# Splitting the routed-row scatter semaphores into three parts and adding clock-warming matmuls between attention, routing and the expert loop

A Trainium2 kernel in raw Bass, reviewed for correctness before it was run.

## The reference

~~~python
import numpy as np
import jax
import jax.numpy as jnp
def _softmax(x, axis=-1):
    return jax.nn.softmax(x, axis=axis)
def _gelu(x):
    return jax.nn.gelu(x, approximate=True)
def _silu(x):
    return jax.nn.silu(x)
def _sigmoid(x):
    return jax.nn.sigmoid(x)
def _layernorm(x, axis=-1, eps=1e-05):
    m = jnp.mean(x, axis=axis, keepdims=True)
    v = jnp.var(x, axis=axis, keepdims=True)
    return (x - m) / jnp.sqrt(v + eps)
def _scatter_add(tgt, idx, src, axis=0):
    return tgt.at[idx].add(src)
def _segment_sum(src, seg, n):
    return jax.ops.segment_sum(src, seg, n)
kernel_name = 'mk_flamingo_gated_d1_seqx_r8_808dc8'
def setup_inputs(seed: int=0):
    np.random.seed(seed)
    _w = jnp.asarray
    def _rec_inputs():
        import jax
        import jax.numpy as jnp
        _rk = jax.random.key(seed)
        x = 7.22e-05 + 1 * jax.random.normal(jax.random.fold_in(_rk, 1), (2, 512, 128), jnp.float32)
        _lenS = 512 - jax.random.randint(jax.random.fold_in(_rk, 7), (2,), 0, max(1, 512 // 4) + 1, jnp.int32)
        _lenS2 = 32 - jax.random.randint(jax.random.fold_in(_rk, 8), (2,), 0, max(1, 32 // 4) + 1, jnp.int32)
        _ctx_1024P = jax.random.normal(jax.random.fold_in(_rk, 11), (2, 16, 128), jnp.float32)
        _ctx_1024c = jax.random.dirichlet(jax.random.fold_in(_rk, 511), 0.3 * jnp.ones((16,), jnp.float32), (2, 32))
        _ctx_1024t = jnp.einsum('bsk,bkd->bsd', _ctx_1024c, _ctx_1024P)
        _ctx_1024t = _ctx_1024t * jax.lax.rsqrt(jnp.mean(jnp.square(_ctx_1024t)) + 1e-12) * 0.953939
        ctx_1024 = 4.13588e-05 + 0.999923 * (_ctx_1024t + 0.3 * jax.random.normal(jax.random.fold_in(_rk, 611), (2, 32, 128), jnp.float32))
        _g = jax.random.normal(jax.random.fold_in(_rk, 9001), (2, 1), jnp.float32)
        _g = jnp.sign(_g) * jnp.maximum(jnp.abs(_g), 1.0) + (_g == 0) * 1.0
        g_xattn = _g[0]
        g_ffn = _g[1]
        return (x, ctx_1024, g_xattn, g_ffn)
    x, ctx_1024, g_xattn, g_ffn = _rec_inputs()
    def _L0_xattn_setup():
        import jax, jax.numpy as jnp
        import numpy as np
        EMBED = 128
        HEADS = 16
        HEAD_DIM = EMBED // HEADS
        key = jax.random.key(seed)
        ks = jax.random.split(key, 10)
        B, N, M = (4, 256, 256)
        s = 1.0 / np.sqrt(EMBED)
        return {'xq': jax.random.normal(ks[0], (B, N, EMBED), jnp.float32), 'xk': jax.random.normal(ks[1], (B, M, EMBED), jnp.float32), 'xv': jax.random.normal(ks[2], (B, M, EMBED), jnp.float32), 'Wq': jax.random.normal(ks[3], (EMBED, EMBED), jnp.float32) * s, 'bq': jnp.zeros((EMBED,), jnp.float32), 'Wk': jax.random.normal(ks[4], (EMBED, EMBED), jnp.float32) * s, 'bk': jnp.zeros((EMBED,), jnp.float32), 'Wv': jax.random.normal(ks[5], (EMBED, EMBED), jnp.float32) * s, 'bv': jnp.zeros((EMBED,), jnp.float32), 'Wo': jax.random.normal(ks[6], (EMBED, EMBED), jnp.float32) * s}
    _L0_xattn_all = _L0_xattn_setup()
    _L0_xattn_in = {k: v for k, v in _L0_xattn_all.items() if k in ('Wq', 'bq', 'Wk', 'bk', 'Wv', 'bv', 'Wo')}
    del _L0_xattn_all
    def _L0_ffn_setup():
        import jax, jax.numpy as jnp
        import numpy as np
        HIDDEN = 128
        INTER = 512
        N_EXPERTS = 8
        TOP_K = 2
        INIT_STD = 0.02
        key = jax.random.key(seed)
        ks = jax.random.split(key, 6)
        x = jax.random.normal(ks[0], (2, 128, HIDDEN), dtype=jnp.float32)
        Wg = jax.random.normal(ks[1], (N_EXPERTS, HIDDEN), dtype=jnp.float32) * INIT_STD
        W1 = jax.random.normal(ks[2], (N_EXPERTS, HIDDEN, INTER), dtype=jnp.float32) * INIT_STD
        b1 = jnp.zeros((N_EXPERTS, INTER), dtype=jnp.float32)
        W2 = jax.random.normal(ks[3], (N_EXPERTS, INTER, HIDDEN), dtype=jnp.float32) * INIT_STD
        b2 = jnp.zeros((N_EXPERTS, HIDDEN), dtype=jnp.float32)
        return {'x': x, 'Wg': Wg, 'W1': W1, 'b1': b1, 'W2': W2, 'b2': b2}
    _L0_ffn_all = _L0_ffn_setup()
    _L0_ffn_in = {k: v for k, v in _L0_ffn_all.items() if k in ('Wg', 'W1', 'b1', 'W2', 'b2')}
    del _L0_ffn_all
    return {'x': x, 'ctx_1024': ctx_1024, 'g_xattn': g_xattn, 'g_ffn': g_ffn, 'L0_xattn_Wq': _L0_xattn_in['Wq'], 'L0_xattn_bq': _L0_xattn_in['bq'], 'L0_xattn_Wk': _L0_xattn_in['Wk'], 'L0_xattn_bk': _L0_xattn_in['bk'], 'L0_xattn_Wv': _L0_xattn_in['Wv'], 'L0_xattn_bv': _L0_xattn_in['bv'], 'L0_xattn_Wo': _L0_xattn_in['Wo'], 'L0_ffn_Wg': _L0_ffn_in['Wg'], 'L0_ffn_W1': _L0_ffn_in['W1'], 'L0_ffn_b1': _L0_ffn_in['b1'], 'L0_ffn_W2': _L0_ffn_in['W2'], 'L0_ffn_b2': _L0_ffn_in['b2']}
def reference(x, ctx_1024, g_xattn, g_ffn, L0_xattn_Wq, L0_xattn_bq, L0_xattn_Wk, L0_xattn_bk, L0_xattn_Wv, L0_xattn_bv, L0_xattn_Wo, L0_ffn_Wg, L0_ffn_W1, L0_ffn_b1, L0_ffn_W2, L0_ffn_b2):
    import jax
    import jax.numpy as jnp
    def _L0_xattn_ref(xq, xk, xv, Wq, bq, Wk, bk, Wv, bv, Wo):
        import jax, jax.numpy as jnp
        import numpy as np
        EMBED = 128
        HEADS = 16
        HEAD_DIM = EMBED // HEADS
        B, N, _ = xq.shape
        M = xk.shape[1]
        scale = HEAD_DIM ** (-0.5)
        q = (xq @ Wq.T + bq).reshape(B, N, HEADS, HEAD_DIM).transpose(0, 2, 1, 3)
        k = (xk @ Wk.T + bk).reshape(B, M, HEADS, HEAD_DIM).transpose(0, 2, 1, 3)
        v = (xv @ Wv.T + bv).reshape(B, M, HEADS, HEAD_DIM).transpose(0, 2, 1, 3)
        scores = jnp.einsum('bhnd,bhmd->bhnm', q, k) * scale
        weights = jax.nn.softmax(scores, axis=-1)
        out = jnp.einsum('bhnm,bhmd->bhnd', weights, v)
        out = out.transpose(0, 2, 1, 3).reshape(B, N, EMBED)
        return out @ Wo.T
    def _L0_ffn_ref(x, Wg, W1, b1, W2, b2):
        import jax, jax.numpy as jnp
        import numpy as np
        HIDDEN = 128
        INTER = 512
        N_EXPERTS = 8
        TOP_K = 2
        INIT_STD = 0.02
        orig_shape = x.shape
        xt = x.reshape(-1, HIDDEN)
        T = xt.shape[0]
        logits = xt @ Wg.T
        topk_logits, topk_idx = jax.lax.top_k(logits, TOP_K)
        w = jax.nn.softmax(topk_logits, axis=-1)
        rows = jnp.arange(T)[:, None]
        gates = jnp.zeros((T, N_EXPERTS), xt.dtype).at[rows, topk_idx].add(w)
        h = jnp.einsum('th,ehi->tei', xt, W1) + b1
        h = jax.nn.gelu(h, approximate=False)
        o = jnp.einsum('tei,eih->teh', h, W2) + b2
        y = jnp.einsum('te,teh->th', gates, o)
        return y.reshape(orig_shape)
    x = x + jnp.tanh(g_xattn[0]) * _L0_xattn_ref(_layernorm(x, axis=-1), ctx_1024, ctx_1024, L0_xattn_Wq, L0_xattn_bq, L0_xattn_Wk, L0_xattn_bk, L0_xattn_Wv, L0_xattn_bv, L0_xattn_Wo)
    x = x + jnp.tanh(g_ffn[0]) * _L0_ffn_ref(_layernorm(x, axis=-1), L0_ffn_Wg, L0_ffn_W1, L0_ffn_b1, L0_ffn_W2, L0_ffn_b2)
    return x
_drawn_inputs = setup_inputs
def setup_inputs(seed=0):
    import zlib
    import numpy as np
    out = dict(_drawn_inputs(seed))
    spreads = {'L0_xattn_bq': (0.0, 0.347),
     'L0_xattn_bk': (0.0, 0.8),
     'L0_xattn_bv': (0.0, 0.1),
     'L0_ffn_b1': (0.0, 0.562),
     'L0_ffn_b2': (0.0, 0.1)}
    factors = {}
    for name, (base, spread) in spreads.items():
        noise = np.random.default_rng([zlib.crc32(name.encode()), seed]).standard_normal(out[name].shape)
        drawn = base * np.exp(spread * noise) if base else spread * noise
        out[name] = jnp.asarray(drawn.astype(out[name].dtype))
    for name, factor in factors.items():
        out[name] = (out[name] * factor).astype(out[name].dtype)
    return out
~~~

## The kernel before

This version passed the check below.

Parts that the change does not touch are left out, as marked.

~~~python
from contextlib import ExitStack
import concourse.bass as bass
from concourse import mybir
ALU = mybir.AluOpType
ACT = mybir.ActivationFunctionType
AX = mybir.AxisListType
F32 = mybir.dt.float32
F16 = mybir.dt.float16
I32 = mybir.dt.int32
U32 = mybir.dt.uint32
BF16 = mybir.dt.bfloat16
LN_EPS = 1e-5
K_SCALE = 16.0
P_LOG_SCALE = 5.545177444479562
O_SCALE = 16.0
WO_SCALE = 16.0
W_SCALE = 256.0
H_SCALE = 16.0
B2_SCALE = 256.0
def gated_block(nc, x, ctx_in, g_xattn, g_ffn, Wq, bq, Wk, bk, Wv, bv, Wo, Wg, W1, b1, W2, b2, out):
    B, N, D = x.shape
    M = ctx_in.shape[1]
    H = 16
    HD = D // H
    E, _, I = W1.shape
    P = 128
    T = N // P
    G = H * M // P
    HG = H // G
    C = I // P
    VC = HG * HD + HG
    BIAS_ROWS = 33
    MAX_ROWS = 32 + H
    K2 = 2
    SPARE = (B * N * K2 - E) // P
    NB = E + SPARE
    RING = 7
    CAP = B * N
    CHUNKS = CAP // P
    RW = D + 2
    ID_AT, GATE_AT = D, D + 1
    ON_DVE = (4, 5, 6, 7)
    ON_POOL = (0, 1, 2, 3)
    W1_HI, W1_LO, W2_HI, W2_LO, B2_AT, B1_AT = 0, I, 2 * I, 3 * I, 4 * I, 4 * I + D
    WR = B1_AT + 2 * C
    B2_ROWS = 33
    assert (B, N, D, M, E, I) == (2, 512, 128, 32, 8, 512)
    R_WG, R_B1, R_ALL = 0, E, E + E * C
    C_SMALL = 2 * D
    assert NB * P >= B * N * K2 and SPARE == 15 and CHUNKS == 8
    with ExitStack() as stack:
        def sb(name, shape, dt):
            return stack.enter_context(nc.sbuf_tensor(name, shape, dt))
        def sem(name):
            return stack.enter_context(nc.semaphore(name))
        bank = [stack.enter_context(nc.psum_tensor(f"bank{i}", [P, 512], F32)) for i in range(8)]
        ones = sb("ones", [P, P], F32)
        ident = sb("ident", [P, P], F32)
        ident_b = sb("ident_b", [P, P], BF16)
        ones33 = sb("ones33", [BIAS_ROWS, P], F16)
        head_mask = sb("head_mask", [P, H], F32)
        group_mask = sb("group_mask", [P, G, HG], F32)
        neg_sel = sb("neg_sel", [MAX_ROWS, G, HG, M], BF16)
        expert_no = sb("expert_no", [P, E], F32)
        ident_h = sb("ident_h", [P, P], F16)
        before = sb("before", [P, P], F16)
        ones_h = sb("ones_h", [P, P], F16)
# ... lines 68 to 122 left out
        zT = k_bd[:, :, :, :].rearrange("p b h m -> p b (h m)")
        rows = sb("rows", [P, B, T, K2, RW], U32)
        rows_h, rows_f, rows_i = (rows[:, :, :, :, :].bitcast(dt) for dt in (F16, F32, I32))
        logits = sb("logits", [P, B, T, E], F32)
        top8 = sb("top8", [P, B, T, E], F32)
        top8_at = sb("top8_at", [P, B, T, E], U32)
        pick = sb("pick", [P, B, T, K2, E], F16)
        chosen = sb("chosen", [P, B, T + 1, E], F16)
        chosen_n = sb("chosen_n", [P, T // 2, E], F16)
        gap = sb("gap", [P, B, T], F32)
        th = sb("th", [P, B, T], F32)
        picked = sb("picked", [P, T, K2, E], F32)
        inside = sb("inside", [P, T, K2], F32)
        slot = sb("slot", [P, B, T, K2], U32)
        fuller = sb("fuller", [1, E, CHUNKS - 1], F32)
        spares = sb("spares", [1, E], F32)
# ... lines 139 to 159 left out
        h_hi, h_lo = h_hl[:, 0], h_hl[:, 1]
        taken = [p_hi[:, b].rearrange("p g n -> p (g n)").bitcast(F32).rearrange("p (k t d) -> p k t d", t=T, k=K2)
                 for b in range(B)]
        o_blk = raw2[:, :, :].rearrange("p e i -> p (e i)")[:, 0:NB * D].rearrange("p (n d) -> p n d", n=NB)
# ... lines 164 to 166 left out
        sent = nc.dram_tensor("sent", [E * CAP, RW], U32).ap()
        made = nc.dram_tensor("made", [K2 * CAP + 4 * P, D], F32).ap()
# ... lines 169 to 178 left out
            sem(n) for n in ("wkT_ps", "ctxT_ps", "bq33_ps", "turned_ps", "kT_ps", "v_ps", "g_ps"))
        ident_done, head_mask_done, sel33_done, ones33_done, warm_done, cleared_early = (
            sem(n) for n in ("ident_done", "head_mask_done", "sel33_done", "ones33_done", "warm_done",
                             "cleared_early"))
        wkT_done, ctxT_done, ctxT4_done, bq33_done, turned_done, tanh_done = (
            sem(n) for n in ("wkT_done", "ctxT_done", "ctxT4_done", "bq33_done", "turned_done", "tanh_done"))
        kbd_done, kq_ps, bias_row_ps, bias_col_ps = (
            sem(n) for n in ("kbd_done", "kq_ps", "bias_row_ps", "bias_col_ps"))
        kq_hi_done, kq_lo_done, bias_hi_done, bias_lo_done, bias_col_done, v_done = (
            sem(n) for n in ("kq_hi_done", "kq_lo_done", "bias_hi_done", "bias_lo_done", "bias_col_done",
                             "v_done"))
        v32_done, v_step, sums_done = sem("v32_done"), sem("v_step"), sem("sums_done")
        wo32_done, wo_hi_done, wo_lo_done = sem("wo32_done"), sem("wo_hi_done"), sem("wo_lo_done")
        dve_step = sem("dve_step")
        xln_done, xT_ps, x_hi_done, x_lo_done = (sem(n) for n in ("xln_done", "xT_ps", "x_hi_done", "x_lo_done"))
        var_done, rstd_done = sem("var_done"), sem("rstd_done")
        scores_ps, max_done, max_split, maxT_ps, maxT_done = (
            sem(n) for n in ("scores_ps", "max_done", "max_split", "maxT_ps", "maxT_done"))
        scoresT_ps, exp_done, p_hi_done, p_hi_dve, p_lo_done = (
            sem(n) for n in ("scoresT_ps", "exp_done", "p_hi_done", "p_hi_dve", "p_lo_done"))
        pv_ps, o_done, oT_ps, o_hi_done, o_lo_done, attn_ps = (
            sem(n) for n in ("pv_ps", "o_done", "oT_ps", "o_hi_done", "o_lo_done", "attn_ps"))
        zln_done, zT_ps, zT_dve, zT_act, rows_done = (
            sem(n) for n in ("zln_done", "zT_ps", "zT_dve", "zT_act", "rows_done"))
        logits_ps, pick_done, counted, gap_done, th_done, rank_ps, slot_done, spare_done = (
            sem(n) for n in ("logits_ps", "pick_done", "counted", "gap_done", "th_done", "rank_ps", "slot_done", "spare_done"))
        b2_hi_done, b2_done, b1_done = sem("b2_hi_done"), sem("b2_done"), sem("b1_done")
        cleared, zeros_done, no_token, rows_twice, weighed = (
            sem(n) for n in ("cleared", "zeros_done", "no_token", "rows_twice", "weighed"))
        scattered = [sem(f"scattered{b}") for b in range(B)]
        z_got = [sem(f"z_got{m}") for m in range((NB + 1) // 2)]
        spare_loaded = [sem(f"spare_loaded{j}") for j in range(RING)]
        put = sem("put")
        back = [[sem(f"back{b}_{k}") for k in range(K2)] for b in range(B)]
        w_hi_act, w_split, w_split_dve = sem("w_hi_act"), sem("w_split"), sem("w_split_dve")
        turn_ps, turn_done, up_ps, gelu_done, hi_done, lo_done, down_ps, o_kept = (
            sem(n) for n in ("turn_ps", "turn_done", "up_ps", "gelu_done", "hi_done", "lo_done", "down_ps", "o_kept"))
        out_done = sem("out_done")
        tok = x.rearrange("b (p t) d -> p b t d", t=T)
        out_tok = out.rearrange("b (p t) d -> p b t d", t=T)
        wkT_bank = bank[3][:, 0:D]
        turned_bank = bank[5][:, 0:C_SMALL + R_ALL]
        ctxT_bank = bank[1][:, 0:B * M]
        bq33_bank = bank[6][:, 0:BIAS_ROWS]
        kT_bank = bank[2][:, 0:B * M]
        g_bank = bank[5][:, C_SMALL + R_ALL:C_SMALL + R_ALL + 2]
        bias_col_bank = [bank[5], bank[7]]
        v_bank = bank[0][:, 0:B * D].rearrange("p (b d) -> p b d", b=B)
        kq_bank = [bank[4], bank[7]]
        bias_row_bank = [bank[6], bank[1]]
        xT_bank = [bank[0], bank[1]]
        scores_bank = [bank[2], bank[3]]
        scoresT_bank = [bank[4], bank[5]]
        maxT_bank = [bank[5], bank[7]]
        half_bank = [bank[0], bank[1]]
        zT_bank = [[bank[2], bank[3]], half_bank]
        route_bank = bank[6]
        up_bank = [bank[2], bank[3], bank[7]]
        turn_bank = [bank[4], bank[0]]
        down_bank = [bank[5], bank[1]]
        TURNS = [tuple(range(j, min(j + 2, NB))) for j in range(0, NB, 2)]
        P_HI_DVE = [(0, 0), (0, 2)]
        HALVES = [slice(0, N // 2), slice(N // 2, N)]
        block = stack.enter_context(nc.Block())
        @block.sync
        def _(sp):
# ... lines 245 to 258 left out
                sp.dma_start(raw1[:, e, :], W1[e]).then_inc(ld_w[e], 16)
                sp.dma_start(raw2[:, e, :].rearrange("p (c d) -> p c d", c=C),
                             W2[e].rearrange("(c p) d -> p c d", p=P)).then_inc(ld_w[e], 16)
            sp.wait_ge(b2_cleared, 1)
            for r in (0, 32):
                sp.dma_start(b2_sb[r:r + 1, :, :], b2.rearrange("(a e) d -> a e d", a=1)).then_inc(ld_b2, 16)
            sp.wait_ge(no_token, 1)
            sp.dma_start(sent.rearrange("(p j r) c -> p j (r c)", p=P, r=4),
                         z_rows[:, 0:4, :].rearrange("p r c -> p (r c)").unsqueeze(1).to_broadcast(
                             [P, E * CAP // (4 * P), 4 * RW])).then_inc(cleared, 16)
            def spare(j):
                sp.wait_ge(spare_done, 1)
                return sp.value_load(spare_v[0:1, j:j + 1], min_val=0, max_val=E * CHUNKS - 1)
            def load_spare(j, v):
                if j == 0:
                    sp.wait_ge(b2_done, 1)
                    sp.wait_ge(b1_done, 1)
                    sp.wait_ge(w_split, 2 * len(ON_POOL))
                    sp.wait_ge(w_split_dve, 2 * len(ON_DVE))
                if j >= RING:
                    sp.wait_ge(down_ps, E + j - RING + 1)
                sp.dma_start(spare_raw[:, (j % RING) * WR // 2:(j % RING + 1) * WR // 2],
                             wall[:, bass.ds((v // CHUNKS) * (WR // 2), WR // 2)]).then_inc(spare_loaded[j % RING], 16)
            def spare_rows(j, v):
                sp.dma_start(z_rows[:, E + j, :], sent[bass.ds(v * P, P), :]).then_inc(z_got[(E + j) // 2], 16)
            first = []
            for j in range(RING):
                first.append(spare(j))
                load_spare(j, first[j])
            for b in range(B):
                sp.wait_ge(scattered[b], 16 * T * K2)
            for j in range(RING):
                spare_rows(j, first[j])
            for j in range(RING, SPARE):
                v = spare(j)
                spare_rows(j, v)
                load_spare(j, v)
            sp.wait_ge(put, 16 * NB)
            for b in range(B):
                sp.dma_start(taken[b][:, 0], made[b * N:(b + 1) * N, :].rearrange("(p t) d -> p t d", t=T)
                             ).then_inc(back[b][0], 16)
            sp.wait_ge(out_done, 1)
            sp.dma_start(out_tok[:, 0], out_sb[:, 0]).then_inc(stored, 16)
            sp.wait_ge(out_done, 3)
            sp.dma_start(out_tok[:, 1, T // 2:T], out_sb[:, 1, T // 2:T]).then_inc(stored, 16)
            sp.wait_ge(stored, 16 * 3)
        @block.gpsimd
        def _(pool):
            gp = nc.gpsimd
            gp.memset(ones[:, :], 1.0).then_inc(pool_step, 1)
            pool.wait_ge(pool_step, 1)
            gp.affine_select(out=ident[:, :], in_=ones[:, :], pattern=[[-1, P]], compare_op=ALU.is_equal, fill=0.0,
                             base=0, channel_multiplier=1).then_inc(ident_done, 1)
            gp.memset(sel33[:, :], 0.0).then_inc(pool_step, 1)
            gp.memset(head_mask[:, :], K_SCALE * HD ** -0.5).then_inc(pool_step, 1)
            gp.memset(neg_half[:, :], -0.5).then_inc(pool_step, 1)
            pool.wait_ge(pool_step, 4)
            for r in (0, 32):
                gp.memset(sel33[:, r:r + 1], 1.0).then_inc(sel33_done, 1)
            gp.affine_select(out=head_mask[:, :], in_=head_mask[:, :], pattern=[[-HD, H]], compare_op=ALU.is_ge,
# ... lines 319 to 348 left out
            rstd_of(1)
            gp.iota(rows_i[:, :, :, :, ID_AT], [[N, B], [1, T], [CAP, K2]], base=0, channel_multiplier=T,
                    allow_small_or_imprecise_dtypes=True).then_inc(route_consts, 1)
            pool.wait_ge(zeros_done, 1)
            gp.iota(z_i[:, 0:4, ID_AT], [[1, 4]], base=K2 * CAP, channel_multiplier=4,
                    allow_small_or_imprecise_dtypes=True).then_inc(no_token, 1)
            gp.iota(spare_no[:, :, :], [[1, SPARE], [0, E - 1]], base=0, channel_multiplier=0,
# ... lines 356 to 379 left out
            def split_weights(e, *which):
                pool.wait_ge(ld_w[e], 32)
                for n in which or range(2):
                    raw, hi, lo = ((raw1, W1_HI, W1_LO), (raw2, W2_HI, W2_LO))[n]
                    pool.wait_ge(w_hi_act, 2 * e + n + 1)
                    gp.tensor_scalar(raw[:, e, :], raw[:, e, :], W_SCALE, 0.0, ALU.mult, ALU.add).then_inc(w_step, 1)
                    pool.wait_ge(w_step, 2 * e + n + 1)
                    gp.tensor_tensor(wall_e[:, e, lo:lo + I], raw[:, e, :], wall_e[:, e, hi:hi + I],
                                     ALU.subtract).then_inc(w_split, 1)
            heads = [P, B, H, HD]
            pool.wait_ge(group_mask_done, 1)
            pool.wait_ge(v32_done, 1)
            v_ = v32[:, :, :].rearrange("p b (h d) -> p b h d", h=H)
            gp.tensor_tensor(v_, v_, group_mask[:, :, :].rearrange("p g h -> p (g h)").unsqueeze(1).unsqueeze(3)
                             .to_broadcast(heads), ALU.mult).then_inc(v_step, 1)
            v_ = v32[:, :, :].rearrange("p b (g c) -> p (b g) c", g=G)
            v_hi = vr[:, :, :, 0:HG * HD].rearrange("p b g c -> p (b g) c")
            pool.wait_ge(v_step, 1)
            gp.tensor_tensor(v_hi, v_, unit[:, :].rearrange("p (u c) -> p u c", c=HG * HD),
                             ALU.mult).then_inc(v_step, 1)
            pool.wait_ge(v_step, 2)
            gp.tensor_tensor(v_lo[:, :, :, :].rearrange("p b g c -> p (b g) c"), v_, v_hi,
                             ALU.subtract).then_inc(v_done, 1)
            split_weights(0)
            split_weights(1)
            pool.wait_ge(p_lo_done, G)
            split_weights(2)
            split_weights(3)
            rstd_of(2)
            def scatter(b, *tiles):
                pool.wait_ge(cleared, 16)
                pool.wait_ge(rows_done, b + 1)
                pool.wait_ge(rows_twice, b + 1)
                pool.wait_ge(slot_done, b + 1)
                pool.wait_ge(weighed, b + 1)
                for t, k in tiles:
                    gp.indirect_dma_start(
                        sent, bass.IndirectOffsetOnAxis(ap=slot[:, b, t, k:k + 1], axis=0),
                        rows[:, b, t, k, :], None).then_inc(scattered[b], 16)
            places = [(t, k) for t in range(T) for k in range(K2)]
            scatter(0, *places[0:3])
            rstd_of(3)
            scatter(0, *places[3:])
            scatter(1, *places)
            for n in range(NB):
                pool.wait_ge(o_kept, n + 1)
                gp.indirect_dma_start(made, bass.IndirectOffsetOnAxis(ap=z_rows[:, n, ID_AT:ID_AT + 1], axis=0),
                                      o_blk[:, n, :], None).then_inc(put, 16)
        @block.scalar
        def _(act):
            ac = nc.scalar
            act.dma_start(ctx_sb[:, :], ctx_in.rearrange("b m d -> (b m) d")).then_inc(ld_ctx, 16)
            def halves_high(dst, b, ready, done):
                for half, cols in enumerate(HALVES):
                    high_half(dst[:, b, cols], half_bank[half][:, 0:N // 2], ready, 2 * b + half + 1, done)
            def high_half(dst, src, ready, value, done):
                act.wait_ge(ready, value)
                ac.copy(dst, src).then_inc(done, 1)
            def weights_high(e, *which):
                act.wait_ge(ld_w[e], 32)
                for n in which or range(2):
                    raw, hi = ((raw1, W1_HI), (raw2, W2_HI))[n]
                    ac.activation(wall_e[:, e, hi:hi + I], raw[:, e, :], ACT.Copy, scale=W_SCALE).then_inc(w_hi_act, 1)
            def kq_high(b):
                high_half(kq_hi[:, b, :], kq_bank[b][:, :], kq_ps, b + 1, kq_hi_done)
            def bias_high(b):
                high_half(bias33[:, b, :], bias_row_bank[b][0:BIAS_ROWS, :], bias_row_ps, b + 1, bias_hi_done)
            def bias_columns(b):
                act.wait_ge(bias_col_ps, b + 1)
                ac.activation(bias_col[:, b, :], bias_col_bank[b][:, 0:G], ACT.Copy, bias=P_LOG_SCALE,
                              scale=1.0 / K_SCALE).then_inc(bias_col_done, 1)
            def max_rows(b):
                act.wait_ge(maxT_ps, b + 1)
# ... lines 453 to 462 left out
            def z_whole():
                for half, cols in enumerate(HALVES):
                    act.wait_ge(zT_ps, 2 + half + 1)
                    ac.copy(zT[:, 1, cols], zT_bank[1][half][:, 0:N // 2]).then_inc(zT_act, 1)
# ... lines 467 to 472 left out
            def keep_turned(m):
                if m == 0:
                    act.wait_ge(w_split, 2 * len(ON_POOL))
                    act.wait_ge(w_split_dve, 2 * len(ON_DVE))
                act.wait_ge(turn_ps, m + 1)
                n, k = TURNS[m][0], len(TURNS[m])
                ac.copy(zTb[:, n:n + k, :, :].rearrange("p n h t -> p (n h t)"),
                        turn_bank[m % 2][:, 0:k * P].bitcast(F16)).then_inc(turn_done, 1)
# ... lines 481 to 526 left out
            exponentials(0, 2)
            exponentials(0, 3)
            p_high(0, 3)
            weights_high(2)
            ac.copy(wall_e[:, :, B1_AT:B1_AT + 2 * C].bitcast(F32),
                    smallT[:, R_B1:R_B1 + E * C].rearrange("p (e c) -> p e c", e=E)).then_inc(b1_done, 1)
            for e in range(3, E):
                weights_high(e)
            bias_columns(1)
            o_high(0)
            max_rows(1)
            act.wait_ge(bias_col_done, 2)
            for g in range(G):
                exponentials(1, g)
                if g < 1:
                    p_high(1, g)
            for g in range(1, G):
                p_high(1, g)
            rows_again(0)
            router_tanh(0)
            o_high(1)
            act.wait_ge(ld_b2, 32)
            act.wait_ge(route_consts, 10)
            ac.activation(wall_e[0:B2_ROWS, :, B2_AT:B2_AT + D], b2_sb[:, :, :], ACT.Copy,
                          scale=B2_SCALE).then_inc(b2_hi_done, 1)
            z_whole()
            rows_again(1)
            router_tanh(1)
            ac.activation(gelu_first[:, :], ones[:, 0:1], ACT.Gelu)
            for b in range(B):
                act.wait_ge(scattered[b], 16 * T * K2)
            for m in range(E // 2):
                act.dma_start(z_rows[:, 2 * m:2 * m + 2, :],
                              sent.rearrange("(e r) c -> r e c", e=E)[0:P, 2 * m:2 * m + 2, :]).then_inc(z_got[m], 16)
            keep_turned(0)
            gelus(0)
            keep_turned(1)
            gelus(1)
            for n in range(2, NB):
                gelus(n)
                for m, blocks in enumerate(TURNS):
                    if m >= 2 and blocks[0] == n + 2:
                        keep_turned(m)
            act.wait_ge(put, 16 * NB)
            for b in range(B):
                act.dma_start(taken[b][:, 1], made[CAP + b * N:CAP + (b + 1) * N, :].rearrange(
                    "(p t) d -> p t d", t=T)).then_inc(back[b][1], 16)
            act.wait_ge(out_done, 2)
            act.dma_start(out_tok[:, 1, 0:T // 2], out_sb[:, 1, 0:T // 2]).then_inc(stored, 16)
        @block.tensor
        def _(pe):
            te = nc.tensor
            def product(out_, a_hi, a_lo, b_hi, b_lo, start=True, stop=True):
                te.matmul(out_, a_hi, b_hi, start=start, stop=False, skip_group_check=True)
                te.matmul(out_, a_hi, b_lo, start=False, stop=False, skip_group_check=True)
                return te.matmul(out_, a_lo, b_hi, start=False, stop=stop, skip_group_check=True)
            def transpose_x(b):
                pe.wait_ge(xln_done, 2 * (b + 1))
                if b:
                    pe.wait_ge(bias_lo_done, 2)
# ... lines 587 to 593 left out
            def bias_row(b):
                te.matmul(bias_row_bank[b][0:BIAS_ROWS, :], bq33[:, :], k_bd[:, b].rearrange("p h m -> p (h m)"),
                          start=True, stop=True).then_inc(bias_row_ps, 1)
            def scores(b, *tiles):
                for t in tiles:
                    if t == 0:
                        pe.wait_ge(x_hi_done, b + 1)
# ... lines 601 to 604 left out
                    if n >= 2:
                        pe.wait_ge(max_done, n - 1)
                    rows = slice(t * P, (t + 1) * P)
                    product(scores_bank[n % 2][:, :], x_hi[:, b, rows], x_lo[:, b, rows], kq_hi[:, b, :],
                            kq_lo[:, b, :], stop=False)
                    if t == 0:
# ... lines 611 to 626 left out
            def begin_transposed(b, g):
                n = b * G + g
                if n >= 2:
                    pe.wait_ge(exp_done, n - 1)
                rows = slice(g * P, (g + 1) * P)
                product(scoresT_bank[n % 2][:, :], kq_hi[:, b, rows], kq_lo[:, b, rows], x_hi[:, b, :],
                        x_lo[:, b, :], stop=False)
            def less_maxima(b, g):
# ... lines 635 to 642 left out
            def values(b):
                pe.wait_ge(p_hi_done, (b + 1) * G - len(P_HI_DVE))
                if b == 0:
                    pe.wait_ge(p_lo_done, G)
                else:
                    pe.wait_ge(p_lo_done, 2 * G)
                for half in range(2):
                    for u in range(2):
                        t = 2 * half + u
                        rows = slice(t * P, (t + 1) * P)
                        for g in range(G):
                            at = (u * G + g) * VC
                            first = u == 0 and g == 0
                            last = u == 1 and g == G - 1
                            full = half_bank[half][:, at:at + VC]
                            te.matmul(full, p_hi[:, b, g, rows], vr[:, b, g, :], start=first, stop=False,
                                      skip_group_check=True)
                            te.matmul(full[:, 0:HG * HD], p_hi[:, b, g, rows], v_lo[:, b, g, :], start=False,
                                      stop=False, skip_group_check=True)
                            t_ = te.matmul(full, p_lo[:, b, g, rows], vr[:, b, g, :], start=False, stop=last,
                                           skip_group_check=True)
                    t_.then_inc(pv_ps, 1)
# ... lines 665 to 671 left out
            def attention_out(b):
                for half in range(2):
                    pe.wait_ge(o_hi_done, 2 * b + half + 1)
                    pe.wait_ge(o_lo_done, 2 * b + half + 1)
                    for u in range(2):
                        rows = slice((2 * half + u) * P, (2 * half + u + 1) * P)
                        t_ = product(half_bank[half][:, u * P:(u + 1) * P], o_hi[:, b, rows], o_lo[:, b, rows],
                                     wo_hi[:, :], wo_lo[:, :], start=(u == 0), stop=(u == 1))
                    t_.then_inc(attn_ps, 1)
# ... lines 681 to 705 left out
            def turn(m):
                if m >= 2:
                    pe.wait_ge(turn_done, m - 1)
                elif m == 1:
                    pe.wait_ge(zT_act, 2)
                pe.wait_ge(z_got[m], 16 if TURNS[m][0] < E else 16 * len(TURNS[m]))
                for i, n in enumerate(TURNS[m]):
                    for h in range(2):
                        at = (2 * i + h) * P // 2
# ... lines 715 to 732 left out
            def down(n):
# ... lines 734 to 745 left out
                t_.then_inc(down_ps, 1)
            def stay_warm(n):
                for _ in range(n):
                    te.matmul(bank[7][:, :], warm[:, 0:P], warm[:, :], start=True, stop=True)
            pe.wait_ge(warm_done, 1)
            stay_warm(5)
            pe.wait_ge(ident_done, 1)
            pe.wait_ge(ld_wk, 16)
            te.transpose(wkT_bank, wk_sb[:, :], ident[:, :]).then_inc(wkT_ps, 1)
            pe.wait_ge(ld_ctx, 16)
            te.transpose(ctxT_bank, ctx_sb[:, :], ident[0:B * M, 0:B * M]).then_inc(ctxT_ps, 1)
            stay_warm(1)
            pe.wait_ge(wkT_done, 1)
            pe.wait_ge(ctxT_done, 1)
# ... lines 760 to 764 left out
            te.matmul(bq33_bank, qkv_rows[:, 0, :], sel33[:, :], start=True, stop=True).then_inc(bq33_ps, 1)
            stay_warm(2)
            pe.wait_ge(ld_wq, 16)
            keys(0)
            stay_warm(3)
            transpose_x(0)
            pe.wait_ge(bq33_done, 1)
# ... lines 772 to 796 left out
            transpose_x(1)
            pe.wait_ge(max_consts, 2)
            transpose_max(0)
            scores_transposed(0, 0)
            scores_transposed(0, 1, 2)
            scores(1, 0)
            scores_transposed(0, 3)
            scores(1, 1, 2)
            pe.wait_ge(v_done, 1)
            pe.wait_ge(sums_done, 1)
            values(0)
            bias_columns(1)
            scores(1, 3)
            transpose_halves(0, half_bank, o32, o_done, oT_ps)
            pe.wait_ge(wo_lo_done, 1)
            attention_out(0)
            begin_transposed(1, 0)
            transpose_max(1)
            begin_transposed(1, 1)
            for g in range(2):
                less_maxima(1, g)
            scores_transposed(1, 2, 3)
            pe.wait_ge(max_done, 2 * T)
            transpose_halves(0, zT_bank[0], zln, zln_done, zT_ps)
            router(0)
            values(1)
            ranks(0)
            transpose_halves(1, half_bank, o32, o_done, oT_ps)
            attention_out(1)
            transpose_halves(1, zT_bank[1], zln, zln_done, zT_ps)
            router(1)
            ranks(1)
            turn(0)
            up(0)
            turn(1)
            up(1)
            for n in range(NB):
                for m, blocks in enumerate(TURNS):
                    if m >= 2 and blocks[0] == n + 3:
                        turn(m)
                if n + 2 < NB:
                    up(n + 2)
                down(n)
        @block.vector
        def _(dve):
            ve = nc.vector
            count = [0]
            def link(ins):
                count[0] += 1
                ins.then_inc(dve_step, 1)
                dve.wait_ge(dve_step, count[0])
            def stats_of(src, b, *tiles):
                for t in tiles:
                    i_ = ve.bn_stats(stats[:, b, t, :], src[:, b, t, :])
                return i_
            def moments_of(b, last_stats):
                link(last_stats)
                for t in range(T):
                    i_ = ve.bn_aggr(moments[:, b, t, :], stats[:, b, t, :])
                link(i_)
                ve.tensor_scalar(var_eps[:, b, :], moments[:, b, :, 1], LN_EPS, None, ALU.add).then_inc(var_done, 1)
            def normalise(dst, src, b, value, done):
                dve.wait_ge(rstd_done, value)
# ... lines 860 to 874 left out
            def bias_low(b):
                low_half(bias33[32:33, b, :], bias_row_bank[b][32:33, :], bias33[32:33, b, :], bias_hi_done,
                         b + 1).then_inc(bias_lo_done, 1)
            def maxima(b, *tiles):
                for t in tiles:
                    n = b * T + t
                    dve.wait_ge(scores_ps, n + 1)
# ... lines 882 to 897 left out
            def gate_constants():
                dve.wait_ge(tanh_done, 1)
                ve.tensor_scalar(half_gate[:, 0:1], tanh_g[:, 1:2], 0.5 / (H_SCALE * W_SCALE), None, ALU.mult)
                link(ve.tensor_scalar(half_gate[:, 1:2], tanh_g[:, 1:2], -0.5 / (H_SCALE * W_SCALE), None, ALU.mult))
            def p_low(b, g):
                if (b, g) in P_HI_DVE:
# ... lines 904 to 919 left out
            def halves_low(dst, high, b, high_done, done):
                for half, cols in enumerate(HALVES):
                    low_half(dst[:, b, cols], half_bank[half][:, 0:N // 2], high[:, b, cols], high_done,
                             2 * b + half + 1).then_inc(done, 1)
            def o_low(b):
                halves_low(o_lo, o_hi, b, o_hi_done, o_lo_done)
            def residual(b):
                for half in range(2):
                    tiles = slice(2 * half, 2 * half + 2)
                    dve.wait_ge(attn_ps, 2 * b + half + 1)
                    link(ve.scalar_tensor_tensor(
                        out=x1[:, b, tiles].rearrange("p t d -> p (t d)"), in0=half_bank[half][:, 0:N // 2],
                        scalar=1.0 / (O_SCALE * WO_SCALE), in1=x_sb[:, b, tiles].rearrange("p t d -> p (t d)"),
                        op0=ALU.mult, op1=ALU.add))
                    i_ = stats_of(x1, b, 2 * half, 2 * half + 1)
                moments_of(b, i_)
            def z_whole():
                for half, cols in enumerate(HALVES):
                    dve.wait_ge(zT_ps, half + 1)
                    ve.tensor_copy(zT[:, 0, cols], zT_bank[0][half][:, 0:N // 2]).then_inc(zT_dve, 1)
# ... lines 940 to 952 left out
            def choose(b):
                for t in range(T):
                    i_ = ve.max_index(top8_at[:, b, t, :], top8[:, b, t, :], logits[:, b, t, :])
                link(i_)
                wide = [P, T, K2, E]
                link(ve.tensor_tensor(pick[:, b], expert_no[:, :].unsqueeze(1).unsqueeze(1).to_broadcast(wide),
                                      top8_at[:, b, :, 0:K2].unsqueeze(3).to_broadcast(wide), ALU.is_equal))
                ve.tensor_tensor(chosen[:, b, 0:T], pick[:, b, :, 0], pick[:, b, :, 1],
                                 ALU.add).then_inc(pick_done, 1)
# ... lines 962 to 966 left out
            def locate(b):
# ... lines 968 to 971 left out
                link(ve.tensor_tensor(picked[:, :, :, :], pick[:, b],
                                      rank.unsqueeze(2).to_broadcast([P, T, K2, E]), ALU.mult))
                link(ve.tensor_reduce(inside[:, :, :], picked[:, :, :, :], AX.X, ALU.add))
                ve.scalar_tensor_tensor(out=slot[:, b], in0=top8_at[:, b, :, 0:K2], scalar=float(CAP),
                                        in1=inside[:, :, :], op0=ALU.mult, op1=ALU.add).then_inc(slot_done, 1)
            def weigh(b):
# ... lines 978 to 981 left out
            def list_spares():
# ... lines 983 to 995 left out
                link(ve.tensor_tensor(spare_chunk[:, :], spare_next[:, :], spare_base[:, :], ALU.subtract))
                link(ve.tensor_scalar(spare_chunk[:, :], spare_chunk[:, :], CHUNKS - 1.0, None, ALU.min))
                ve.scalar_tensor_tensor(out=spare_v[:, :], in0=spare_expert[:, :], scalar=float(CHUNKS),
                                        in1=spare_chunk[:, :], op0=ALU.mult, op1=ALU.add).then_inc(spare_done, 1)
# ... lines 1000 to 1006 left out
            def split_hidden(n):
# ... lines 1008 to 1010 left out
                k = n % 3
                ve.tensor_scalar(h_hi[:, k, :, :], h32[k][:, :, :], H_SCALE, None, ALU.mult).then_inc(hi_done, 1)
                dve.wait_ge(hi_done, n + 1)
                ve.scalar_tensor_tensor(out=h_lo[:, k, :, :], in0=h32[k][:, :, :], scalar=H_SCALE,
                                        in1=h_hi[:, k, :, :], op0=ALU.mult, op1=ALU.subtract).then_inc(lo_done, 1)
            def keep_out(n):
                dve.wait_ge(down_ps, n + 1)
                if n == 0:
                    dve.wait_ge(w_split, 2 * len(ON_POOL))
                    dve.wait_ge(w_split_dve, 2 * len(ON_DVE))
                ve.tensor_scalar(o_blk[:, n, :], down_bank[n % 2][:, 0:D], z_f[:, n, GATE_AT:GATE_AT + 1], None,
                                 ALU.mult).then_inc(o_kept, 1)
            def finish(b, *parts):
# ... lines 1024 to 1111 left out
INS = ["x", "ctx_1024", "g_xattn", "g_ffn", "L0_xattn_Wq", "L0_xattn_bq", "L0_xattn_Wk", "L0_xattn_bk", "L0_xattn_Wv",
       "L0_xattn_bv", "L0_xattn_Wo", "L0_ffn_Wg", "L0_ffn_W1", "L0_ffn_b1", "L0_ffn_W2", "L0_ffn_b2"]
def kernel(**inputs):
# ... lines 1115 to 1119 left out
    for name in INS:
        a = np.ascontiguousarray(inputs[name])
        arrays[name] = a
        args.append(nc.dram_tensor(name, a.shape, mybir.dt.from_np(a.dtype), kind="ExternalInput").ap())
    out = nc.dram_tensor("out", arrays["x"].shape, F32, kind="ExternalOutput").ap()
# ... lines 1125 to 1128 left out
~~~

## The change

The tensor engine idles around the routing of the second batch, so its clock may drop before the expert matmuls start. The change fills those gaps with dummy matmuls into bank 7. The last burst is released once six of the second batch's eight scatters have landed. To give that point a semaphore of its own, the scatter stores are counted on three semaphores of 8, 6 and 2 stores, and every reader of `sent` waits for all three.

~~~diff
--- before.py
+++ after.py
@@ -34,8 +34,9 @@
     K2 = 2
     SPARE = (B * N * K2 - E) // P
     NB = E + SPARE
     RING = 7
+    SENT = (8, 6, 2)
     CAP = B * N
     CHUNKS = CAP // P
     RW = D + 2
     ID_AT, GATE_AT = D, D + 1
@@ -204,9 +205,9 @@
             sem(n) for n in ("logits_ps", "pick_done", "counted", "gap_done", "th_done", "rank_ps", "slot_done", "spare_done"))
         b2_hi_done, b2_done, b1_done = sem("b2_hi_done"), sem("b2_done"), sem("b1_done")
         cleared, zeros_done, no_token, rows_twice, weighed = (
             sem(n) for n in ("cleared", "zeros_done", "no_token", "rows_twice", "weighed"))
-        scattered = [sem(f"scattered{b}") for b in range(B)]
+        scattered = [sem(f"scattered{part}") for part in range(len(SENT))]
         z_got = [sem(f"z_got{m}") for m in range((NB + 1) // 2)]
         spare_loaded = [sem(f"spare_loaded{j}") for j in range(RING)]
         put = sem("put")
         back = [[sem(f"back{b}_{k}") for k in range(K2)] for b in range(B)]
@@ -284,10 +285,10 @@
             first = []
             for j in range(RING):
                 first.append(spare(j))
                 load_spare(j, first[j])
-            for b in range(B):
-                sp.wait_ge(scattered[b], 16 * T * K2)
+            for part, stores in enumerate(SENT):
+                sp.wait_ge(scattered[part], 16 * stores)
             for j in range(RING):
                 spare_rows(j, first[j])
             for j in range(RING, SPARE):
                 v = spare(j)
@@ -405,23 +406,24 @@
             pool.wait_ge(p_lo_done, G)
             split_weights(2)
             split_weights(3)
             rstd_of(2)
-            def scatter(b, *tiles):
+            def scatter(b, part, *tiles):
                 pool.wait_ge(cleared, 16)
                 pool.wait_ge(rows_done, b + 1)
                 pool.wait_ge(rows_twice, b + 1)
                 pool.wait_ge(slot_done, b + 1)
                 pool.wait_ge(weighed, b + 1)
                 for t, k in tiles:
                     gp.indirect_dma_start(
                         sent, bass.IndirectOffsetOnAxis(ap=slot[:, b, t, k:k + 1], axis=0),
-                        rows[:, b, t, k, :], None).then_inc(scattered[b], 16)
+                        rows[:, b, t, k, :], None).then_inc(scattered[part], 16)
             places = [(t, k) for t in range(T) for k in range(K2)]
-            scatter(0, *places[0:3])
+            scatter(0, 0, *places[0:3])
             rstd_of(3)
-            scatter(0, *places[3:])
-            scatter(1, *places)
+            scatter(0, 0, *places[3:])
+            scatter(1, 1, *places[0:6])
+            scatter(1, 2, *places[6:])
             for n in range(NB):
                 pool.wait_ge(o_kept, n + 1)
                 gp.indirect_dma_start(made, bass.IndirectOffsetOnAxis(ap=z_rows[:, n, ID_AT:ID_AT + 1], axis=0),
                                       o_blk[:, n, :], None).then_inc(put, 16)
@@ -552,10 +554,10 @@
             z_whole()
             rows_again(1)
             router_tanh(1)
             ac.activation(gelu_first[:, :], ones[:, 0:1], ACT.Gelu)
-            for b in range(B):
-                act.wait_ge(scattered[b], 16 * T * K2)
+            for part, stores in enumerate(SENT):
+                act.wait_ge(scattered[part], 16 * stores)
             for m in range(E // 2):
                 act.dma_start(z_rows[:, 2 * m:2 * m + 2, :],
                               sent.rearrange("(e r) c -> r e c", e=E)[0:P, 2 * m:2 * m + 2, :]).then_inc(z_got[m], 16)
             keep_turned(0)
@@ -822,11 +824,16 @@
             values(1)
             ranks(0)
             transpose_halves(1, half_bank, o32, o_done, oT_ps)
             attention_out(1)
+            stay_warm(6)
             transpose_halves(1, zT_bank[1], zln, zln_done, zT_ps)
             router(1)
+            stay_warm(4)
             ranks(1)
+            stay_warm(36)
+            pe.wait_ge(scattered[1], 16 * 6)
+            stay_warm(14)
             turn(0)
             up(0)
             turn(1)
             up(1)
~~~

## The check

The check is the build for the chip, then a run in the instruction-level simulator with its race detector on. The run must end, and the outputs must be finite and agree with the reference within bounds. The ways it can end:

A. it passes
B. a data race: two accesses to the same memory (SBUF, PSUM or DRAM) that nothing orders, a PSUM bank conflict among them
C. a semaphore race: a wait that different increments can meet, or an increment or clear that is not ordered with a wait and can change what the wait sees
D. deadlock or hang: instructions wait on each other for ever, whether the build finds the cycle, the simulator stops, or the run times out
E. NaN or inf turns up in an output or on the way
F. wrong values: finite, but they differ from the reference by more than the check allows
G. a read of memory that was never written or still holds another tile's data, or an access out of bounds
H. the build refuses the kernel: no space, an operand or instruction that the hardware rules do not allow, or a check of the builder such as low-precision accumulation
I. the chip stops the program with an error

## The review, before the run

**Scatter counts.** `places` has T*K2 = 8 entries.
- `scatter(0, 0, *places[0:3])` and `scatter(0, 0, *places[3:])` put 3 + 5 = 8 stores on `scattered[0]`, which ends at 128.
- `scatter(1, 1, *places[0:6])` gives 6 stores, 96.
- `scatter(1, 2, *places[6:])` gives 2 stores, 32.

These match `SENT = (8, 6, 2)`. SP and ACT both wait for `16 * stores` on every part before reading `sent`, so all 16 stores are still covered. The batch index `b` still selects `slot`, `rows` and the four readiness waits. Only the increment uses `part`.

**Partial waits.** The DMA page of the Trainium skill says that only the full count shows a DMA's data has landed, because each store's 16 increments arrive independently. A wait for 96 on a semaphore carrying 128 could be met by a mixture of stores. The new `pe.wait_ge(scattered[1], 16 * 6)` waits for the final value of its own semaphore, so only one set of increments can meet it. Nothing clears it. It guards no data, since `turn(0)` still waits for `z_got[0]`.

**Deadlock.** Six scatters of batch 1 need `rows_done`, `rows_twice`, `slot_done` and `weighed` at 2, plus `cleared`. The PE part of that chain ends with `ranks(1)`, which is issued before the wait. Previously PE stopped next in `turn(0)` on `z_got[0]`, which ACT issues only after all 16 scatters. The new wait is weaker than that one. SP's waits on `down_ps` occur only for j >= RING, after the first spare rows, and are unchanged.

**Bank 7.** `stay_warm` writes `bank[7][:, :]`. The other users are `kq_bank[1]`, `bias_col_bank[1]`, `maxT_bank[1]` and `up_bank[2]`.
- The first new burst comes after `attention_out(1)`.
- The `kq` readers finish before `scores(1, …)` can use the split operands.
- ACT reads the bias columns before `max_rows(1)`, and its exponentials also wait for `bias_col_done` 2.
- `max_rows(1)` reads `maxT_bank[1]`. Its SBUF result feeds `less_maxima(1, g)`, which PE issues before `values(1)`. The wait on `maxT_done` there lies in omitted lines, but the earlier passing version needed it for that SBUF operand.
- The next user is `up(2)`, behind the warming on the same engine. Its reader waits for `up_ps`.

During the bursts ACT and DVE work on banks 0, 1 and 6, so no PSUM bank conflict appears. The PSUM page of the Trainium skill ties a conflict to two engines on one bank and quadrant.

**Written bits.** Each warming matmul has `start=True, stop=True`, so it leaves no open group. `up` already reuses banks holding older data, including bank 7 at n = 5. Leftover bits in bank 7 are therefore nothing new to it.

**Names and order.** `stay_warm` is defined before its new calls. `turn` and `up` are unmoved. One extra semaphore is needed; the visible ones number about 120, against 256 in hardware.

**Numerics.** No result reads the warming output. Routing, weights and stores are unchanged.

**Least trust: `warm` itself.** It was read only near the start, and now it is read late. This kernel overlays buffers (`zT` on `k_bd`, `o_blk` on `raw2`, `taken` on `p_hi`), and the declaration of `warm` is omitted. If its bytes were lent to a later tensor, the late reads would race with that writer unless something orders the two. No visible line shows it sharing bytes with another buffer, and it needs little space (512 columns), so a separate allocation is likelier. A lesser doubt is an omitted line that still waits for 128 on `scattered[1]`, which would hang. All visible readers of `sent` were converted.

Chances: A 87%, B 5%, C 1.5%, D 2.5%, E 0.5%, F 1%, G 1%, H 1%, I 0.5%.

Forecast: A.

## The result

The version passed the check. It also gave the right result on a Trainium2 chip.

## An earlier try

An earlier version of this change failed with a semaphore race:

~~~text
SemaphoreRace: PE (I-1497) waits for semaphore $208 scattered1 >= 16, which can be met by Pool (I-644) (incremented it to 16) and also by Pool (I-665) (incremented it to 128): on hardware the wait may pass after either.
~~~

From that version to this one:

~~~diff
--- before.py
+++ after.py
@@ -29,18 +29,19 @@
     HG = H // G
     C = I // P
     VC = HG * HD + HG
     BIAS_ROWS = 33
     MAX_ROWS = 32 + H
     K2 = 2
     SPARE = (B * N * K2 - E) // P
     NB = E + SPARE
     RING = 7
+    SENT = (8, 6, 2)
     CAP = B * N
     CHUNKS = CAP // P
     RW = D + 2
     ID_AT, GATE_AT = D, D + 1
     ON_DVE = (4, 5, 6, 7)
     ON_POOL = (0, 1, 2, 3)
     W1_HI, W1_LO, W2_HI, W2_LO, B2_AT, B1_AT = 0, I, 2 * I, 3 * I, 4 * I, 4 * I + D
     WR = B1_AT + 2 * C
     B2_ROWS = 33
@@ -199,19 +200,19 @@
         pv_ps, o_done, oT_ps, o_hi_done, o_lo_done, attn_ps = (
             sem(n) for n in ("pv_ps", "o_done", "oT_ps", "o_hi_done", "o_lo_done", "attn_ps"))
         zln_done, zT_ps, zT_dve, zT_act, rows_done = (
             sem(n) for n in ("zln_done", "zT_ps", "zT_dve", "zT_act", "rows_done"))
         logits_ps, pick_done, counted, gap_done, th_done, rank_ps, slot_done, spare_done = (
             sem(n) for n in ("logits_ps", "pick_done", "counted", "gap_done", "th_done", "rank_ps", "slot_done", "spare_done"))
         b2_hi_done, b2_done, b1_done = sem("b2_hi_done"), sem("b2_done"), sem("b1_done")
         cleared, zeros_done, no_token, rows_twice, weighed = (
             sem(n) for n in ("cleared", "zeros_done", "no_token", "rows_twice", "weighed"))
-        scattered = [sem(f"scattered{b}") for b in range(B)]
+        scattered = [sem(f"scattered{part}") for part in range(len(SENT))]
         z_got = [sem(f"z_got{m}") for m in range((NB + 1) // 2)]
         spare_loaded = [sem(f"spare_loaded{j}") for j in range(RING)]
         put = sem("put")
         back = [[sem(f"back{b}_{k}") for k in range(K2)] for b in range(B)]
         w_hi_act, w_split, w_split_dve = sem("w_hi_act"), sem("w_split"), sem("w_split_dve")
         turn_ps, turn_done, up_ps, gelu_done, hi_done, lo_done, down_ps, o_kept = (
             sem(n) for n in ("turn_ps", "turn_done", "up_ps", "gelu_done", "hi_done", "lo_done", "down_ps", "o_kept"))
         out_done = sem("out_done")
         tok = x.rearrange("b (p t) d -> p b t d", t=T)
@@ -279,20 +280,20 @@
                     sp.wait_ge(down_ps, E + j - RING + 1)
                 sp.dma_start(spare_raw[:, (j % RING) * WR // 2:(j % RING + 1) * WR // 2],
                              wall[:, bass.ds((v // CHUNKS) * (WR // 2), WR // 2)]).then_inc(spare_loaded[j % RING], 16)
             def spare_rows(j, v):
                 sp.dma_start(z_rows[:, E + j, :], sent[bass.ds(v * P, P), :]).then_inc(z_got[(E + j) // 2], 16)
             first = []
             for j in range(RING):
                 first.append(spare(j))
                 load_spare(j, first[j])
-            for b in range(B):
-                sp.wait_ge(scattered[b], 16 * T * K2)
+            for part, stores in enumerate(SENT):
+                sp.wait_ge(scattered[part], 16 * stores)
             for j in range(RING):
                 spare_rows(j, first[j])
             for j in range(RING, SPARE):
                 v = spare(j)
                 spare_rows(j, v)
                 load_spare(j, v)
             sp.wait_ge(put, 16 * NB)
             for b in range(B):
                 sp.dma_start(taken[b][:, 0], made[b * N:(b + 1) * N, :].rearrange("(p t) d -> p t d", t=T)
@@ -400,33 +401,34 @@
             pool.wait_ge(v_step, 2)
             gp.tensor_tensor(v_lo[:, :, :, :].rearrange("p b g c -> p (b g) c"), v_, v_hi,
                              ALU.subtract).then_inc(v_done, 1)
             split_weights(0)
             split_weights(1)
             pool.wait_ge(p_lo_done, G)
             split_weights(2)
             split_weights(3)
             rstd_of(2)
-            def scatter(b, *tiles):
+            def scatter(b, part, *tiles):
                 pool.wait_ge(cleared, 16)
                 pool.wait_ge(rows_done, b + 1)
                 pool.wait_ge(rows_twice, b + 1)
                 pool.wait_ge(slot_done, b + 1)
                 pool.wait_ge(weighed, b + 1)
                 for t, k in tiles:
                     gp.indirect_dma_start(
                         sent, bass.IndirectOffsetOnAxis(ap=slot[:, b, t, k:k + 1], axis=0),
-                        rows[:, b, t, k, :], None).then_inc(scattered[b], 16)
+                        rows[:, b, t, k, :], None).then_inc(scattered[part], 16)
             places = [(t, k) for t in range(T) for k in range(K2)]
-            scatter(0, *places[0:3])
+            scatter(0, 0, *places[0:3])
             rstd_of(3)
-            scatter(0, *places[3:])
-            scatter(1, *places)
+            scatter(0, 0, *places[3:])
+            scatter(1, 1, *places[0:6])
+            scatter(1, 2, *places[6:])
             for n in range(NB):
                 pool.wait_ge(o_kept, n + 1)
                 gp.indirect_dma_start(made, bass.IndirectOffsetOnAxis(ap=z_rows[:, n, ID_AT:ID_AT + 1], axis=0),
                                       o_blk[:, n, :], None).then_inc(put, 16)
         @block.scalar
         def _(act):
             ac = nc.scalar
             act.dma_start(ctx_sb[:, :], ctx_in.rearrange("b m d -> (b m) d")).then_inc(ld_ctx, 16)
             def halves_high(dst, b, ready, done):
@@ -547,20 +549,20 @@
             o_high(1)
             act.wait_ge(ld_b2, 32)
             act.wait_ge(route_consts, 10)
             ac.activation(wall_e[0:B2_ROWS, :, B2_AT:B2_AT + D], b2_sb[:, :, :], ACT.Copy,
                           scale=B2_SCALE).then_inc(b2_hi_done, 1)
             z_whole()
             rows_again(1)
             router_tanh(1)
             ac.activation(gelu_first[:, :], ones[:, 0:1], ACT.Gelu)
-            for b in range(B):
-                act.wait_ge(scattered[b], 16 * T * K2)
+            for part, stores in enumerate(SENT):
+                act.wait_ge(scattered[part], 16 * stores)
             for m in range(E // 2):
                 act.dma_start(z_rows[:, 2 * m:2 * m + 2, :],
                               sent.rearrange("(e r) c -> r e c", e=E)[0:P, 2 * m:2 * m + 2, :]).then_inc(z_got[m], 16)
             keep_turned(0)
             gelus(0)
             keep_turned(1)
             gelus(1)
             for n in range(2, NB):
                 gelus(n)
@@ -822,22 +824,21 @@
             values(1)
             ranks(0)
             transpose_halves(1, half_bank, o32, o_done, oT_ps)
             attention_out(1)
             stay_warm(6)
             transpose_halves(1, zT_bank[1], zln, zln_done, zT_ps)
             router(1)
             stay_warm(4)
             ranks(1)
-            for n in range(T * K2):
-                pe.wait_ge(scattered[0], 16 * T * K2)
-                pe.wait_ge(scattered[1], 16 * (n + 1))
-                stay_warm(4)
+            stay_warm(36)
+            pe.wait_ge(scattered[1], 16 * 6)
+            stay_warm(14)
             turn(0)
             up(0)
             turn(1)
             up(1)
             for n in range(NB):
                 for m, blocks in enumerate(TURNS):
                     if m >= 2 and blocks[0] == n + 3:
                         turn(m)
                 if n + 2 < NB:
~~~

## Which parts matter

Each of these was run through the same check:

- the change without its part at lines 208 to 208 (from `scattered = [sem(f"scattered{b}") for b in range(B)]`) of the kernel before: was refused by the build ("IndexError: list index out of range /   line 1132, in kernel: gated_block(nc, *args, out) /   line 244, in gated_block: @block.sync")
- the change without its part at lines 288 to 289 (from `for b in range(B):`) of the kernel before: deadlocked ("DeadlockException: Deadlock detected! / simulate(): machine quiescent with 15 timeline(s) still parked — deadlock: /   core 0 I-1746: parked on DeviceAcquire { device: Engine { engine: PE, component: WAIT_STAGE }, role: OTHER, parts: DeviceParts { mask: 65535, mode: 0 } }")
- the change without its part at lines 556 to 829 (from `for b in range(B):`) of the kernel before: deadlocked ("DeadlockException: Deadlock detected! / simulate(): machine quiescent with 41 timeline(s) still parked — deadlock: /   core 0 I-1492: parked on DeviceAcquire { device: Engine { engine: PE, component: WAIT_STAGE }, role: OTHER, parts: DeviceParts { mask: 65535, mode: 0 } }")

## Why

**The new PE wait.** `pe.wait_ge(scattered[1], 16 * 6)` is met in one way only. `scatter(1, 1, *places[0:6])` is the sole source of increments on that semaphore: six stores of 16, 96 in all. If any increment of any store is missing, the value is below 96.

The earlier try decides this point. There all eight stores of the second batch counted on `scattered[1]`, and PE waited for `16 * (n + 1)` on each trip. The tool refused it: `scattered1 >= 16, which can be met by Pool (I-644) (incremented it to 16) and also by Pool (I-665) (incremented it to 128)`. Those waits only paced dummy matmuls, and the first of them was still refused. The passing version gave the first six stores their own semaphore and waited once, for that semaphore's final value. It also dropped PE's wait on `scattered[0]` and changed the lengths of the bursts.

**The readers of `sent`.** `SENT = (8, 6, 2)` agrees with the stores: 3 + 5, 6 and 2, giving 128, 96 and 32. SP and ACT wait for `16 * stores` on all three parts, so all 16 stores have landed before `z_rows` is loaded. Three runs show how tightly these pieces depend on one another.

- With the old list of two semaphores, the build stopped with `IndexError: list index out of range`, raised under `@block.sync`, where SP's loop reaches index 2.
- With the old SP loop, the run deadlocked. SP waits for 128 on `scattered[1]` after its first seven `load_spare` calls and before any `spare_rows`. Pool's last increment there brings it to 96, and Pool then goes on to its `o_kept` loop. This is not a cycle: nothing is left to raise the semaphore. By the code PE then has no way past `turn(4)`, in trip n = 5, which needs 32 on `z_got[4]` from those loads. The message names a parked PE instruction and does not say which wait it is.
- With the old ACT loop, the run deadlocked for the same reason. ACT waits for 128 before its first load into `z_rows`, so `turn(0)` on PE never gets `z_got[0]`. That run also lacked the warming calls and the PE wait, which belong to the same part.

**Order on PE.** `ranks(1)` stands before the new wait. Pool's second-batch stores need `slot_done` at 2, which comes out of the ranking. With the wait placed above `ranks(1)`, PE would probably wait for stores that need its own later work (not run). The lines of `locate` that wait for the ranks and define `rank` are left out.

**Bank 7.** `stay_warm` writes `bank[7]`, which also serves `kq_bank[1]`, `bias_col_bank[1]`, `maxT_bank[1]` and `up_bank[2]`. The first new burst follows `attention_out(1)`. By then PE has issued `less_maxima(1, g)`, which should depend on ACT's copy out of `maxT_bank[1]` (the bodies of `less_maxima` and `max_rows` are left out). The next user, `up(2)`, is behind the bursts on the same engine. A burst placed between `transpose_max(1)` and that copy would overwrite the maxima (not run).

**Not settled.** No run removes the warming calls alone, or the `scatter` edit alone. That the late reads of `warm` meet no unordered writer, and that bank 7's readers are finished, rests partly on lines left out and on the race detector reporting nothing. No timing is shown, so whether the 60 dummy matmuls help is open.

## On a chip

A simulator pass leaves open how a store's increments really arrive and whether the bursts keep the PE clock up; the right result on a Trainium2 chip answers for the values of that run, not for speed. The Trainium skill's TensorE page says the clock gate follows a free-running activity window of about 3.4 µs, so the effect of fixed counts such as 36 and 14 can vary from run to run. Nothing shown measures it.

## The review in hindsight

The forecast was right. The step that decided it is "waits for the final value of its own semaphore, so only one set of increments can meet it", after the review had worked out that a wait for 96 on a semaphore carrying 128 could be met by a mixture of stores. The earlier try failed on that kind of partial wait.

The review also named an unconverted wait for 128 on `scattered[1]` as a way to hang. The two runs with an old reader loop did hang.

One step is loose. It counts about 120 visible semaphores against 256 and stops there. The earlier try's message prints `scattered1` as `$208`, and about 36 visible semaphores are created after it. If numbers are handed out in rising order, which is not shown, far less room was left than that comparison suggests. The build accepted the extra one, so the conclusion stands.

## What to carry to other kernels

When an engine must react part-way through a series of DMA stores, give the stores up to that point their own semaphore and wait for its final value. A partial value on a shared semaphore was refused here even though the wait protected no data. After dividing a semaphore, recount the total on each new one and convert every waiter: one old full-count wait left behind deadlocked the run, on SP and on ACT alike.
